# A change to a kernel

A Trainium2 kernel in raw Bass. Each change is traced through the code before it is run; then its result is given, and at the end why.

## The inputs

From the reference program:

~~~python
kernel_name = 'mk_xattn_ffn_d1_seqx_r8_0f091e'
~~~

The reference program's inputs, by name, type and shape:

~~~text
x: float32 [2, 512, 128]
ctx_1024: float32 [2, 77, 128]
mask_Bx1xSxS2_ik1: int32 [2, 1, 512, 77]
L0_xattn_Wv: float32 [8, 8]
L0_xattn_Wk: float32 [8, 8]
L0_xattn_Wq: float32 [8, 8]
L0_xattn_Wo: float32 [128, 128]
L0_xattn_bo: float32 [128]
L0_ffn_router_w: float32 [8, 128]
L0_ffn_w_fc: float32 [8, 512, 128]
L0_ffn_w_proj: float32 [8, 128, 512]
L0_ffn_shared_fc: float32 [512, 128]
L0_ffn_shared_proj: float32 [128, 512]
~~~

## The kernel

This version passes the check below. Parts that the changes do not touch are left out, as marked.

~~~python
from collections import namedtuple
from contextlib import ExitStack
import concourse.bass as bass
from concourse import mybir
F32 = mybir.dt.float32
F32R = mybir.dt.float32r
BF16 = mybir.dt.bfloat16
I32 = mybir.dt.int32
ALU = mybir.AluOpType
ACT = mybir.ActivationFunctionType
AX_X = mybir.AxisListType.X
P = 128
B, S, D = 2, 512, 128
NT = B * S // P
TB = S // P
H, HD = 16, 8
SK = 77
SKP = 80
UH = H // 2
JH = 4
NU = NT * 2
UPB = TB * 2
CH = UH * SKP // P
NE = 8
NN = NE + 1
FF = 512
FT = FF // P
BPN = B * FT
NB = NN * BPN
LAG = 6
LOOP = (3, 2)
TLAG = 3
PNR = 4
WARM = 9
EPS = 1e-5
MASKED = -1e20
SCALE = 1.0 / float(D) ** 0.5
SMALL = 3 * HD
Net = namedtuple("Net", "n half odd")
def net(n):
    return Net(n, n // 2, n % 2)
def following(m):
    return Net(m.n + 1, m.half + 1 if m.odd else m.half, 1 - m.odd)
def preceding(m):
    return Net(m.n - 1, m.half if m.odd else m.half - 1, 1 - m.odd)
def slot_of(m):
    return 1 - m.odd
def known(m):
    return isinstance(m.n, int)
UNITS = [(0, 0), (1, 0), (0, 1), (1, 1)] + [(n, h) for n in range(2, NN) for h in range(B)]
BLOCKS = [(net(n), h, f) for n, h in UNITS for f in range(FT)]
EARLY = 2 * BPN
def number(block):
    m, h, f = block
    if known(m):
        return UNITS.index((m.n, h)) * FT + f
    return BPN * m.n + FT * h + f
def back(block, d):
    m, h, f = block
    if known(m):
        return BLOCKS[number(block) - d]
    q = FT * h + f - d
    return (m, q // FT, q % FT) if q >= 0 else (preceding(m), (q + BPN) // FT, (q + BPN) % FT)
def place(block):
    m, h, f = block
    return number(block) % BPN if known(m) else FT * h + f
def on_pool(block):
    m, h, f = block
    return f == FT - 1 or (known(m) and m.n < 2 and f == 1)
def low_count(block):
    m, h, f = block
    if known(m):
        return sum(on_pool(b) == on_pool(block) for b in BLOCKS[:number(block) + 1])
    early = EARLY // FT
    if on_pool(block):
        return early + 2 * m.n + h + 1
    return 3 * (2 * m.n + h) + f + 1 - early
def xattn_moe(nc, x, ctx_t, mask, small, wo_r, bo, w_all, out):
    ctx = ExitStack()
    with ctx:
        def sb(name, shape, dt):
            return ctx.enter_context(nc.sbuf_tensor(name, shape, dt))
        def sem(name):
            return ctx.enter_context(nc.semaphore(name))
        root_dram = nc.dram_tensor("root_dram", (NE, B * S), F32).ap()
# ... lines 86 to 102 left out
        xn_hi = sb("xn_hi", [P, B, S], F32R)
        xn_lo = sb("xn_lo", [P, B, S], F32R)
# ... lines 105 to 108 left out
        hid_hi = shared[:, 0:BPN * S].rearrange("p (i s) -> p i s", i=BPN)
        hid_lo = shared[:, BPN * S:2 * BPN * S].rearrange("p (i s) -> p i s", i=BPN)
# ... lines 111 to 127 left out
        x2 = sb("x2", [P, NT, D], F32)
        xn2 = sb("xn2", [P, NT, D], F32)
        xn2_t = sb("xn2_t", [P, B, S], F32)
        x2_hi = sb("x2_hi", [P, B, S], F32R)
        x2_lo = sb("x2_lo", [P, B, S], F32R)
# ... lines 133 to 142 left out
        w_raw = sb("w_raw", [P, 2, 2 * FF], F32)
        w_hi = sb("w_hi", [P, 2, 2 * FF], F32R)
        w_lo = sb("w_lo", [P, 2, 2 * FF], F32R)
        root_b = sb("root_b", [P, 2, B, S], F32)
        xs = sb("xs", [P, B, S], F32)
        xs_hi = sb("xs_hi", [P, B, S], F32R)
        xs_lo = sb("xs_lo", [P, B, S], F32R)
# ... lines 150 to 153 left out
        ps = ctx.enter_context(nc.psum_tensor("ps", [P, 8, 512], F32))
        PROB_BANK = (4, 5)
        Y_BANK = (4, 5)
        PV_BANK, MISC_BANK = 6, 7
        ROOT_BANK = (6, 7)
        SPREAD_BANK = (5, 6)
        X_BANK = (6, 7, 4, 5)
# ... lines 161 to 177 left out
        score_done, max_done, sub_done, exp_done, sum_done, rec_done, norm_done = (sem(n) for n in (
            "score_done", "max_done", "sub_done", "exp_done", "sum_done", "rec_done", "norm_done"))
        pt_done, pt_read, pv_half, attn_read, proj_o = (sem(n) for n in (
            "pt_done", "pt_read", "pv_half", "attn_read", "proj_o"))
        x2_done, xt2_done, xn2_read, x2_hi_done, x2_lo_done = (sem(n) for n in (
            "x2_done", "xt2_done", "xn2_read", "x2_hi_done", "x2_lo_done"))
# ... lines 184 to 187 left out
        w_hi_done = [sem("w_hi_done_up"), sem("w_hi_done_down")]
        w_lo_done = [sem("w_lo_done_up"), sem("w_lo_done_down")]
        xs_first_done = sem("xs_first_done")
        xs_done, xs_hi_done, xs_lo_done = sem("xs_done"), sem("xs_hi_done"), sem("xs_lo_done")
        hid_lo_pool_done = sem("hid_lo_pool_done")
        up_done, relu_done, square_done, hid_hi_done, hid_lo_done, down_done = (sem(n) for n in (
            "up_done", "relu_done", "square_done", "hid_hi_done", "hid_lo_done", "down_done"))
        y_read, y_t_done, y_ready = sem("y_read"), sem("y_t_done"), sem("y_ready")
        def at_least(eng, s, n):
            if not isinstance(n, int) or n > 0:
                eng.wait_ge(s, n)
        def heads_of(bank):
            return ps[:, bank, 0:JH * SK].rearrange("p (j k) -> p j k", k=SK)
        def wait_low(eng, b):
            eng.wait_ge(hid_lo_pool_done if on_pool(b) else hid_lo_done, low_count(b))
        def part_of(part):
            return slice(part * FF, (part + 1) * FF)
        UP, DOWN = 0, 1
        def run_networks(eng, network):
            first, pairs = LOOP
            for n in range(2, first):
                network(net(n))
            with eng.Fori(0, pairs) as k:
                network(Net(2 * k + first, k + first // 2, 1))
                network(Net(2 * k + first + 1, k + first // 2 + 1, 0))
            for n in range(first + 2 * pairs, NN):
                network(net(n))
        block = ctx.enter_context(nc.Block())
        @block.sync
        def _(sp):
# ... lines 218 to 226 left out
            sp.dma_start(bo_sb[:, :], bo.partition_broadcast(P)).then_inc(bo_in, 16)
            def load_w(m, part):
                slot = slot_of(m)
                at_least(sp, w_lo_done[part], m.n - 1)
                sp.dma_start(w_raw[:, slot, part_of(part)], w_all[m.n, :, part_of(part)])\
                  .then_inc(w_in[slot][part], 16)
            def load_root(m, h):
                slot = slot_of(m)
                at_least(sp, xs_done, 2 * (m.n - 4) + h + 1)
                sp.dma_start(root_b[:, slot, h, :],
                             root_dram[m.n - 1, h * S:(h + 1) * S].partition_broadcast(P))\
                  .then_inc(root_in[slot][h], 16)
# ... lines 239 to 260 left out
        def _(pool):
            steps = [0]
            def link(ins):
                steps[0] += 1
                ins.then_inc(pool_step, 1)
                pool.wait_ge(pool_step, steps[0])
# ... lines 267 to 276 left out
            def root_inverse(i, which, g):
                pool.wait_ge(var_ready, i + 1)
                pool.tensor_tensor(rstd[:, which, g * TB:(g + 1) * TB], var_eps[:, which, g * TB:(g + 1) * TB],
                                   minus_half[:, :], ALU.pow).then_inc(rstd_ready, 1)
            def mask_to_bias(b):
                pool.wait_ge(mask_in[b], 16)
                pool.tensor_scalar(mask_bias[:, b * TB:(b + 1) * TB, :], mask_sb[:, b * TB:(b + 1) * TB, :],
                                   0.0, MASKED, ALU.is_equal, ALU.mult).then_inc(bias_ready, 1)
# ... lines 285 to 294 left out
            def normalise(k):
                pool.wait_ge(rec_done, k + 1)
                at_least(pool, pt_done, 2 * (k - PNR + 1))
                pool.tensor_tensor(prob_n[:, k % PNR, :, 0:SK], prob[:, k % 2, :, :],
                                   s_rec[:, k % 2, :].unsqueeze(2).broadcast_to([P, UH, SK]),
                                   ALU.mult).then_inc(norm_done, 1)
            def v_blocks(b):
                pool.wait_ge(kv_read, 2)
                pool.tensor_tensor(vblk_t[:, b, :, 0:SK], v_t[:, b, :].unsqueeze(1).broadcast_to([P, H, SK]),
                                   head_mask[:, :].unsqueeze(2).broadcast_to([P, H, SK]),
                                   ALU.mult).then_inc(vblk_t_ready, 1)
            def split_lo(m, part):
                slot, at = slot_of(m), part_of(part)
                pool.wait_ge(w_hi_done[part], m.n + 1)
                pool.tensor_tensor(w_lo[:, slot, at], w_raw[:, slot, at], w_hi[:, slot, at].bitcast(F32),
                                   ALU.subtract).then_inc(w_lo_done[part], 1)
            def key_blocks_low(half):
                pool.wait_ge(kq_split, 2)
                heads = slice(half * UH, half * UH + UH)
                pool.tensor_tensor(kblk_lo[:, 1, heads, :],
                                   kq_lo[:, 1, :].bitcast(F32).unsqueeze(1).broadcast_to([P, UH, SK]),
                                   head_mask[:, heads].unsqueeze(2).broadcast_to([P, UH, SK]), ALU.mult)\
                    .then_inc(kblk_lo1_ready, 1)
# ... lines 318 to 336 left out
            def roots(b):
                pool.wait_ge(top2_done, b + 1)
                link(pool.tensor_tensor(r_w[:, b, :, :], r_w[:, b, :, :], half[:, :, :], ALU.pow))
                link(pool.tensor_tensor(r_term[:, :, :, :], r_sel[:, b, :, :, :],
                                        r_w[:, b, :, :].unsqueeze(3).broadcast_to([P, 2, TB, NE]), ALU.mult))
                pool.tensor_tensor(root[:, b, :, :], r_term[:, 0, :, :], r_term[:, 1, :, :], ALU.add)\
                    .then_inc(root_done, 1)
                pool.wait_ge(root_done, b + 1)
            def scale_x(m, h):
                pool.wait_ge(root_in[slot_of(m)][h], 16 * m.half)
                pool.wait_ge(xs_lo_done, 2 * (m.n - 2) + h + 1)
                pool.tensor_tensor(xs[:, h, :], xn2_t[:, h, :], root_b[:, slot_of(m), h, :], ALU.mult)\
                    .then_inc(xs_done, 1)
            def hid_low(b):
                pool.wait_ge(hid_hi_done, number(b) + 1)
                pool.tensor_tensor(hid_lo[:, place(b), :], hid[:, b[2], :], hid_hi[:, place(b), :].bitcast(F32),
                                   ALU.subtract).then_inc(hid_lo_pool_done, 1)
            roots(0)
            root_inverse(3, 1, 1)
            for i in range(1, EARLY - 1, 2):
                hid_low(BLOCKS[i])
                if i == 7:
                    roots(1)
                if i == 11:
                    scale_x(net(2), 0)
                if i == 13:
                    split_lo(net(2), UP)
                    scale_x(net(2), 1)
            def network(m):
                last = known(m) and m.n == NN - 1
                if not last:
                    scale_x(following(m), 0)
                if not (known(m) and m.n == 2):
                    split_lo(m, DOWN)
                hid_low(back((m, 0, 0), 1))
                if known(m) and m.n == 2:
                    split_lo(m, DOWN)
                if not last:
                    split_lo(following(m), UP)
                    scale_x(following(m), 1)
                hid_low((m, 0, FT - 1))
# ... lines 378 to 380 left out
        def _(act):
# ... lines 382 to 384 left out
            act.wait_ge(kv_done, 1)
            act.activation(k_t[:, :], ps[:, PROB_BANK[0], 0:B * SK], ACT.Copy).then_inc(kv_read, 1)
            act.activation(v_t[:, :, :].rearrange("p b k -> p (b k)"),
                           ps[:, PROB_BANK[0], 256:256 + B * SK], ACT.Copy).then_inc(kv_read, 1)
            for t in range(TB):
                act.wait_ge(xt_done, t + 1)
                act.activation(xn_hi[:, 0, t * P:(t + 1) * P], ps[:, X_BANK[t], 0:P], ACT.Copy)\
                    .then_inc(xn_hi_done, 1)
            def exps(k):
                act.wait_ge(sub_done, k + 1)
                at_least(act, norm_done, k - 1)
                act.activation(prob[:, k % 2, :, :], s_sub[:, k % 2, :, :], ACT.Exp, scale=SCALE)\
                    .then_inc(exp_done, 1)
            def read_transposed(k):
                b, half, qt = k // UPB, k % UPB // TB, k % TB
                if b > 0:
                    act.wait_ge(pv_half, half + 1)
                at = 0
                for i, cnt in enumerate((3, CH - 3)):
                    act.wait_ge(pt_done, 2 * k + i + 1)
                    act.activation(prob_t[:, half, at:at + cnt, qt * P:(qt + 1) * P],
                                   ps[:, PROB_BANK[i], 0:cnt * P].rearrange("p (c q) -> p c q", q=P),
                                   ACT.Copy).then_inc(pt_read, 1)
                    at += cnt
            def read_attn(b):
                act.wait_ge(pv_half, 2 * b + 2)
                if b > 0:
                    act.wait_ge(proj_o, b)
                act.activation(attn_t[:, :], ps[:, PV_BANK, :], ACT.Copy).then_inc(attn_read, 1)
            def read_xn2(b):
                act.wait_ge(xt2_done, TB * (b + 1))
                act.activation(xn2_t[:, b, :], ps[:, MISC_BANK, :], ACT.Copy).then_inc(xn2_read, 1)
            def split_hi(m, part):
                slot, at = slot_of(m), part_of(part)
                act.wait_ge(w_in[slot][part], 16 * (m.half + 1))
                if not known(m) or m.n >= 2:
                    done = (up_done, down_done)[part]
                    act.wait_ge(done, number((net(0), 1, FT - 1)) + 1 if known(m) and m.n == 2 else BPN * (m.n - 1))
                act.activation(w_hi[:, slot, at], w_raw[:, slot, at], ACT.Copy).then_inc(w_hi_done[part], 1)
            def router_exp(b):
                act.wait_ge(logit_read, b + 1)
                act.activation(r_exp[:, b, :, :], r_exp[:, b, :, :], ACT.Exp).then_inc(rexp_done, 1)
            for k in range(NU + TLAG):
# ... lines 428 to 431 left out
                if k == 6:
                    act.wait_ge(xt_done, NT)
                    act.activation(xn_hi[:, 1, :], ps[:, PV_BANK, :], ACT.Copy).then_inc(xn_hi_done, 1)
                if 3 <= k < 8:
                    r = k - 3
# ... lines 437 to 441 left out
                    read_transposed(k - TLAG)
                if k in (8, 9, 10, 11):
                    split_hi(net((k - 8) // 2), k % 2)
                if k == 18:
                    read_xn2(0)
            def relu(b):
                i, f = number(b), b[2]
                act.wait_ge(up_done, i + 1)
                at_least(act, square_done, i - 1)
                act.activation(hid_r[:, f % 2, :], ps[:, f, :], ACT.Relu).then_inc(relu_done, 1)
            def square(b):
                i, f = number(b), b[2]
                act.wait_ge(relu_done, i + 1)
                if not isinstance(i, int) or i >= FT:
                    wait_low(act, back(b, FT))
                act.activation(hid[:, f, :], hid_r[:, f % 2, :], ACT.Square).then_inc(square_done, 1)
            def read_root(b):
                act.wait_ge(root_t_done, b + 1)
                act.activation(root_t[:, b, :], ps[0:TB * NE, ROOT_BANK[b], 0:P], ACT.Copy).then_inc(root_t_read, 1)
            router_exp(0)
            read_attn(1)
            for i in range(EARLY):
                relu(BLOCKS[i])
                if i > 0 and i != FT:
                    square(BLOCKS[i - 1])
                if i == FT - 1:
                    square(BLOCKS[i])
                    read_root(0)
                    read_xn2(1)
                    router_exp(1)
                if i == 11:
                    read_root(1)
                if i == 13:
                    split_hi(net(2), UP)
            def network(m):
                for h in range(B):
                    for f in range(FT):
                        relu((m, h, f))
                        square(back((m, h, f), 1))
                        if known(m) and m.n == 2 and (h, f) == (0, 3):
                            split_hi(m, DOWN)
                        if not (known(m) and m.n == NN - 1):
                            if (h, f) == (0, 1):
                                split_hi(following(m), UP)
                            if (h, f) == (B - 1, FT - 1):
                                split_hi(following(m), DOWN)
            run_networks(act, network)
            square(BLOCKS[NB - 1])
            for h in range(B):
                act.wait_ge(down_done, NB if h else NB - FT)
                act.activation(y_t[:, h, :], ps[:, Y_BANK[h], :], ACT.Copy).then_inc(y_read, 1)
        @block.vector
        def _(dve):
            steps = [0]
            def step(ins):
                steps[0] += 1
                ins.then_inc(dve_step, 1)
            def link(ins):
                step(ins)
                dve.wait_ge(dve_step, steps[0])
            def layer_norm_stats(which, src, g):
                for t in range(g * TB, (g + 1) * TB):
                    last = dve.bn_stats(stats[:, which, t, :], src[:, t, :])
                link(last)
                for t in range(g * TB, (g + 1) * TB):
                    last = dve.bn_aggr(mv[:, which, t, :], stats[:, which, t, :])
                link(last)
                dve.tensor_scalar(var_eps[:, which, g * TB:(g + 1) * TB], mv[:, which, g * TB:(g + 1) * TB, 1],
                                  EPS, None, ALU.add).then_inc(var_ready, 1)
            def layer_norm_apply(i, which, src, dst, g):
                dve.wait_ge(rstd_ready, i + 1)
                for t in range(g * TB, (g + 1) * TB):
                    dve.tensor_scalar(dst[:, t, :], src[:, t, :], mv[:, which, t, 0:1],
                                      rstd[:, which, t:t + 1], ALU.subtract, ALU.mult).then_inc(xn_ready, 1)
# ... lines 516 to 531 left out
            def key_blocks(dst, src, b, half, ready):
                heads = slice(half * UH, half * UH + UH)
                dve.tensor_tensor(dst[:, b, heads, :],
                                  src[:, b, :].bitcast(F32).unsqueeze(1).broadcast_to([P, UH, SK]),
                                  head_mask[:, heads].unsqueeze(2).broadcast_to([P, UH, SK]), ALU.mult)\
                    .then_inc(ready, 1)
# ... lines 538 to 544 left out
            def scores_max(k):
                dve.wait_ge(score_done, k + 1)
                dve.tensor_reduce(s_max[:, k % 2, :].rearrange("p (g j) -> p g j", j=JH),
                                  ps[:, 2 * (k % 2):2 * (k % 2) + 2, 0:JH * SK]
                                  .rearrange("p g (j k) -> p g j k", k=SK), AX_X, ALU.max)\
                    .then_inc(max_done, 1)
            def scores_sub(k):
                dve.wait_ge(max_done, k + 1)
                at_least(dve, exp_done, k - 1)
                dve.tensor_tensor(s_sub[:, k % 2, :, :].rearrange("p (g j) k -> p g j k", j=JH),
                                  ps[:, 2 * (k % 2):2 * (k % 2) + 2, 0:JH * SK]
                                  .rearrange("p g (j k) -> p g j k", k=SK),
                                  s_max[:, k % 2, :].rearrange("p (g j) -> p g j", j=JH).unsqueeze(3)
                                  .broadcast_to([P, 2, JH, SK]), ALU.subtract).then_inc(sub_done, 1)
            def probs_sum(k):
                dve.wait_ge(exp_done, k + 1)
                dve.tensor_reduce(s_sum[:, k % 2, :], prob[:, k % 2, :, :], AX_X, ALU.add).then_inc(sum_done, 1)
            def probs_rec(k):
                dve.wait_ge(sum_done, k + 1)
                at_least(dve, norm_done, k - 1)
                dve.reciprocal(s_rec[:, k % 2, :], s_sum[:, k % 2, :]).then_inc(rec_done, 1)
            def residual(b):
                dve.wait_ge(proj_o, b + 1)
                dve.wait_ge(xbo_ready, 1)
                dve.tensor_tensor(x2[:, b * TB:(b + 1) * TB, :],
                                  ps[:, MISC_BANK, :].rearrange("p (t d) -> p t d", d=D),
                                  x_bo[:, b * TB:(b + 1) * TB, :], ALU.add).then_inc(x2_done, 1)
                dve.wait_ge(x2_done, b + 1)
            def split_x2(b):
                dve.wait_ge(xn2_read, b + 1)
                dve.tensor_copy(x2_hi[:, b, :], xn2_t[:, b, :]).then_inc(x2_hi_done, 1)
                dve.wait_ge(x2_hi_done, b + 1)
                dve.tensor_tensor(x2_lo[:, b, :], xn2_t[:, b, :], x2_hi[:, b, :].bitcast(F32), ALU.subtract)\
                    .then_inc(x2_lo_done, 1)
            for k in range(NU + 1):
                if k < NU:
                    scores_max(k)
# ... lines 582 to 598 left out
                if k == 7:
                    dve.wait_ge(xn_hi_done, TB + 1)
                    dve.tensor_tensor(xn_lo[:, 1, :], ps[:, PV_BANK, :], xn_hi[:, 1, :].bitcast(F32),
                                      ALU.subtract).then_inc(xn_lo_done, 1)
                if k == 16:
                    residual(0)
                    layer_norm_stats(1, x2, 0)
                    layer_norm_apply(2, 1, x2, xn2, 0)
            split_x2(0)
            def router_sub(b):
                dve.wait_ge(logit_done, b + 1)
                logits = ps[:, (MISC_BANK, PV_BANK)[b], 0:TB * NE].rearrange("p (t e) -> p t e", e=NE)
                link(dve.tensor_reduce(r_s[:, 0, :], logits, AX_X, ALU.max))
                dve.tensor_tensor(r_exp[:, b, :, :], logits,
                                  r_s[:, 0, :].unsqueeze(2).broadcast_to([P, TB, NE]), ALU.subtract)\
                    .then_inc(logit_read, 1)
            def over_experts(a):
                return a.unsqueeze(2).broadcast_to([P, TB, NE])
            order = prio[:, :].unsqueeze(1).broadcast_to([P, TB, NE])
            def router_first(b):
                dve.wait_ge(rexp_done, b + 1)
                link(dve.tensor_reduce(r_s[:, 0, :], r_exp[:, b, :, :], AX_X, ALU.add))
                link(dve.reciprocal(r_s[:, 1, :], r_s[:, 0, :]))
                link(dve.tensor_tensor(r_p[:, :, :], r_exp[:, b, :, :], over_experts(r_s[:, 1, :]), ALU.mult))
                link(dve.tensor_reduce(r_s[:, 2, :], r_p[:, :, :], AX_X, ALU.max))
                link(dve.tensor_tensor(r_a[:, :, :], r_p[:, :, :], over_experts(r_s[:, 2, :]), ALU.is_equal))
                link(dve.tensor_tensor(r_a[:, :, :], r_a[:, :, :], order, ALU.mult))
                link(dve.tensor_reduce(r_s[:, 4, :], r_a[:, :, :], AX_X, ALU.max))
            def router_second(b):
                link(dve.tensor_tensor(r_sel[:, b, 0, :, :], r_a[:, :, :], over_experts(r_s[:, 4, :]), ALU.is_equal))
                link(dve.scalar_tensor_tensor(r_a[:, :, :], r_sel[:, b, 0, :, :], -2.0, r_p[:, :, :],
                                              ALU.mult, ALU.add))
                link(dve.tensor_reduce(r_s[:, 3, :], r_a[:, :, :], AX_X, ALU.max))
            def router_weight(b):
                step(dve.tensor_tensor(r_a[:, :, :], r_a[:, :, :], over_experts(r_s[:, 3, :]), ALU.is_equal))
                link(dve.tensor_tensor(r_s[:, 6, :], r_s[:, 2, :], r_s[:, 3, :], ALU.add))
                step(dve.tensor_tensor(r_a[:, :, :], r_a[:, :, :], order, ALU.mult))
                link(dve.tensor_scalar(r_s[:, 6, :], r_s[:, 6, :], 1e-9, None, ALU.max))
                step(dve.tensor_reduce(r_s[:, 5, :], r_a[:, :, :], AX_X, ALU.max))
                link(dve.reciprocal(r_s[:, 7, :], r_s[:, 6, :]))
                step(dve.tensor_tensor(r_sel[:, b, 1, :, :], r_a[:, :, :], over_experts(r_s[:, 5, :]), ALU.is_equal))
                dve.wait_ge(dve_step, steps[0])
                dve.tensor_tensor(r_w[:, b, :, :], r_s[:, 2:4, :],
                                  r_s[:, 7, :].unsqueeze(1).broadcast_to([P, 2, TB]), ALU.mult)\
                   .then_inc(top2_done, 1)
            def hid_high(b):
                i = number(b)
                dve.wait_ge(square_done, i + 1)
                at_least(dve, down_done, i - BPN + 1)
                dve.tensor_copy(hid_hi[:, place(b), :], hid[:, b[2], :]).then_inc(hid_hi_done, 1)
            def hid_low(b):
                dve.wait_ge(hid_hi_done, number(b) + 1)
                dve.tensor_tensor(hid_lo[:, place(b), :], hid[:, b[2], :], hid_hi[:, place(b), :].bitcast(F32),
                                  ALU.subtract).then_inc(hid_lo_done, 1)
            def split_xs(m, h):
                k = 2 * (m.n - 1) + h
                if known(m) and m.n == 1:
                    dve.wait_ge(xs_first_done, h + 1)
                else:
                    dve.wait_ge(xs_done, k - 1)
                    dve.wait_ge(up_done, number((net(1), h, FT - 1)) + 1 if known(m) and m.n == 2
                                else FT * (2 * m.n + h - 1))
                dve.tensor_copy(xs_hi[:, h, :], xs[:, h, :]).then_inc(xs_hi_done, 1)
                dve.wait_ge(xs_hi_done, k + 1)
                dve.tensor_tensor(xs_lo[:, h, :], xs[:, h, :], xs_hi[:, h, :].bitcast(F32), ALU.subtract)\
                    .then_inc(xs_lo_done, 1)
            def scale_x_first(h):
                dve.wait_ge(spread_done, h + 1)
                dve.tensor_tensor(xs[:, h, :], xn2_t[:, h, :], ps[:, SPREAD_BANK[h], :], ALU.mult)\
                    .then_inc(xs_first_done, 1)
                split_xs(net(1), h)
# ... lines 670 to 672 left out
            router_second(0)
            router_weight(0)
            residual(1)
            layer_norm_stats(1, x2, 1)
            scale_x_first(0)
            layer_norm_apply(3, 1, x2, xn2, 1)
            def hidden(b, prev):
                hid_high(b)
                if prev is not None and not on_pool(prev):
                    hid_low(prev)
            for i in range(EARLY):
                hidden(BLOCKS[i], BLOCKS[i - 1] if i else None)
                if i == 3:
                    split_x2(1)
                    router_sub(1)
                if i in (4, 5, 6):
                    (router_first, router_second, router_weight)[i - 4](1)
                if i == 10:
                    scale_x_first(1)
                if i == 13:
                    split_xs(net(2), 0)
            def network(m):
                for h in range(B):
                    for f in range(FT):
                        hidden((m, h, f), back((m, h, f), 1))
                        if known(m) and m.n == 2 and (h, f) == (0, 1):
                            split_xs(m, 1)
                        if f == FT - 1 and not (known(m) and m.n == NN - 1):
                            split_xs(following(m), h)
            run_networks(dve, network)
            for h in range(B):
                dve.wait_ge(y_t_done, h + 1)
                dve.tensor_tensor(y_out[:, h * TB:(h + 1) * TB, :],
                                  ps[:, (PV_BANK, MISC_BANK)[h], :].rearrange("p (t d) -> p t d", d=D),
                                  x2[:, h * TB:(h + 1) * TB, :], ALU.add).then_inc(y_ready, 1)
        @block.tensor
        def _(pe):
            def three(out_ap, w, wl, m, ml, start, stop):
                pe.matmul(out_ap, lhsT=w, rhs=m, start=start, stop=False)
                pe.matmul(out_ap, lhsT=w, rhs=ml, start=False, stop=False)
                return pe.matmul(out_ap, lhsT=wl, rhs=m, start=False, stop=stop)
# ... lines 714 to 718 left out
            def bd_of(i):
                return bd[:, i, :, :].rearrange("p h e -> p (h e)")
            pe.matmul(ps[:, PROB_BANK[0], 0:B * SK], lhsT=bd_of(0), rhs=ctx_sb[:, :], start=True, stop=True)
            pe.matmul(ps[:, PROB_BANK[0], 256:256 + B * SK], lhsT=bd_of(2), rhs=ctx_sb[:, :],
                      start=True, stop=True).then_inc(kv_done, 1)
            pe.wait_ge(kv_read, 1)
            pe.matmul(ps[:, PROB_BANK[1], 0:B * SK], lhsT=bd_of(1), rhs=k_t[:, :],
                      start=True, stop=True).then_inc(kq_done, 1)
            def transpose_x(i, src, g, bank, done):
                for t in range(TB):
                    pe.wait_ge(xn_ready, TB * i + t + 1)
                    pe.transpose(ps[:, bank, t * P:(t + 1) * P], src[:, g * TB + t, :], ident[:, :])\
                        .then_inc(done, 1)
# ... lines 732 to 766 left out
            def transpose_probs(k):
                pe.wait_ge(norm_done, k + 1)
                pe.wait_ge(const_ready, 3)
                at_least(pe, pt_read, 2 * k)
                rows = prob_n[:, k % PNR, :, :].rearrange("p h k -> p (h k)")
                for c in range(CH):
                    i, at = (0, c) if c < 3 else (1, c - 3)
                    ins = pe.transpose(ps[:, PROB_BANK[i], at * P:(at + 1) * P],
                                       rows[:, c * P:(c + 1) * P], ident[:, :])
                    if c in (2, CH - 1):
                        ins.then_inc(pt_done, 1)
            def pv(b, c):
                half = c // CH
                if c % CH == 0:
                    pe.wait_ge(pt_read, 2 * (UPB * b + TB * (half + 1)))
                    pe.wait_ge(vblk_ready, 5)
                    if b > 0 and c == 0:
                        pe.wait_ge(attn_read, b)
                ins = pe.matmul(ps[:, PV_BANK, :], lhsT=vblk[:, b * 2 * CH + c, :],
                                rhs=prob_t[:, half, c % CH, :], start=(c == 0), stop=(c == 2 * CH - 1))
                if c % CH == CH - 1:
                    ins.then_inc(pv_half, 1)
            def project_out(b):
                pe.wait_ge(attn_read, b + 1)
                if b == 0:
                    pe.wait_ge(wo_in, 16)
                    pe.wait_ge(vblk_ready, 5)
                else:
                    pe.wait_ge(logit_read, b)
                for t in range(TB):
                    last = pe.matmul(ps[:, MISC_BANK, t * P:(t + 1) * P], lhsT=attn_t[:, t * P:(t + 1) * P],
                                     rhs=wo_sb[:, 0:D], start=True, stop=True)
                last.then_inc(proj_o, 1)
# ... lines 800 to 835 left out
            def logits(b):
                pe.wait_ge(xn2_read, b + 1)
                if b == 1:
                    pe.wait_ge(root_t_read, 1)
                for t in range(TB):
                    last = pe.matmul(ps[:, (MISC_BANK, PV_BANK)[b], t * NE:(t + 1) * NE], lhsT=xn2_t[:, b, t * P:(t + 1) * P],
                                     rhs=wo_sb[:, D:D + NE], start=True, stop=True)
                last.then_inc(logit_done, 1)
            def transpose_root(b):
                pe.wait_ge(root_done, b + 1)
                if b == 0:
                    pe.wait_ge(attn_read, 2)
                else:
                    pe.wait_ge(xn2_read, 2)
                pe.transpose(ps[0:TB * NE, ROOT_BANK[b], 0:P], root[:, b, :, :].rearrange("p t e -> p (t e)"),
                             ident[:, :]).then_inc(root_t_done, 1)
            def spread_root(b):
                if b == 0:
                    pe.wait_ge(pt_read, 2 * NU)
                else:
                    pe.wait_ge(logit_read, 2)
                pe.wait_ge(root_done, b + 1)
                for t in range(TB):
                    last = pe.transpose(ps[:, SPREAD_BANK[b], t * P:(t + 1) * P],
                                        root[:, b, t, 0:1].broadcast_to([P, P]), ident[:, :])
                last.then_inc(spread_done, 1)
            def up(b):
                m, h, f = b
                i, slot = number(b), slot_of(m)
                first = known(m) and m.n == 0
                if isinstance(i, int) and i < FT:
                    pe.wait_ge(sub_done, NU - 1 + f // 2)
                at_least(pe, relu_done, i - FT + 1)
                if h == 0 and f == 0:
                    pe.wait_ge(w_lo_done[UP], m.n + 1)
                if f == 0:
                    if first:
                        pe.wait_ge(x2_lo_done, h + 1)
                    else:
                        pe.wait_ge(xs_lo_done, 2 * (m.n - 1) + h + 1)
                hi, lo = (x2_hi, x2_lo) if first else (xs_hi, xs_lo)
                w = slice(f * P, (f + 1) * P)
                three(ps[:, f, :], w_hi[:, slot, w], w_lo[:, slot, w], hi[:, h, :], lo[:, h, :], True, True)\
                    .then_inc(up_done, 1)
            def down(b):
                m, h, f = b
                slot, at = slot_of(m), place(b)
                if known(m) and m.n == 0 and f == 0:
                    if h == 0:
                        pe.wait_ge(pt_read, 2 * NU)
                    else:
                        pe.wait_ge(xs_first_done, 1)
                if h == 0 and f == 0:
                    pe.wait_ge(w_lo_done[DOWN], m.n + 1)
                wait_low(pe, b)
                w = slice(FF + f * P, FF + (f + 1) * P)
                three(ps[:, Y_BANK[h], :], w_hi[:, slot, w], w_lo[:, slot, w], hid_hi[:, at, :], hid_lo[:, at, :],
                      known(m) and m.n == 0 and f == 0, known(m) and m.n == NN - 1 and f == FT - 1)\
                    .then_inc(down_done, 1)
            pv(1, CH)
            logits(0)
            for c in range(CH + 1, 2 * CH):
                pv(1, c)
            for i in range(EARLY):
                up(BLOCKS[i])
                if i >= LAG:
                    down(BLOCKS[i - LAG])
                if i == 1:
                    project_out(1)
                if i == 3:
                    spread_root(0)
                    transpose_root(0)
                if i == 5:
                    pe.wait_ge(x2_done, 2)
                    transpose_x(3, xn2, 1, MISC_BANK, xt2_done)
                if i == 6:
                    logits(1)
                if i == 9:
                    spread_root(1)
                    transpose_root(1)
            def network(m):
                for h in range(B):
                    for f in range(FT):
                        up((m, h, f))
                        down(back((m, h, f), LAG))
# ... lines 921 to 929 left out
def kernel(x, ctx_1024, mask_Bx1xSxS2_ik1, L0_xattn_Wv, L0_xattn_Wk, L0_xattn_Wq, L0_xattn_Wo, L0_xattn_bo,
# ... lines 931 to 935 left out
    down = np.concatenate([np.asarray(L0_ffn_shared_proj)[None], np.asarray(L0_ffn_w_proj)])
    down = down.reshape(NN, D, FT, P).transpose(0, 3, 2, 1).reshape(NN, P, FF)
# ... lines 938 to 949 left out
    for name, a in arrays.items():
        arrays[name] = a = np.ascontiguousarray(a)
        args.append(nc.dram_tensor(name, a.shape, mybir.dt.from_np(a.dtype), kind="ExternalInput").ap())
    args.append(nc.dram_tensor("out", (B * S, D), F32, kind="ExternalOutput").ap())
# ... lines 954 to 957 left out
~~~

## The check

Each version is built for the chip and then run in the instruction-level simulator with its race detector on. The run must end, and the outputs must be finite and agree with the reference within bounds. A version can fail by a data race, a semaphore race, a deadlock, NaN or inf, wrong values, a read of memory that it has not written, or a refusal by the build. The simulator fills memory that was never written with NaN and refuses most reads of bytes that still belong to an earlier tile.

## Change 1, to the kernel above

~~~diff
--- before.py
+++ after.py
@@ -28,7 +28,7 @@
 BPN = B * FT
 NB = NN * BPN
 LAG = 6
-LOOP = (3, 2)
+LOOP = (4, 2)
 TLAG = 3
 PNR = 4
 WARM = 9
@@ -47,9 +47,9 @@
     return 1 - m.odd
 def known(m):
     return isinstance(m.n, int)
-UNITS = [(0, 0), (1, 0), (0, 1), (1, 1)] + [(n, h) for n in range(2, NN) for h in range(B)]
+UNITS = [(0, 0), (1, 0), (0, 1), (2, 0), (1, 1), (2, 1)] + [(n, h) for n in range(3, NN) for h in range(B)]
 BLOCKS = [(net(n), h, f) for n, h in UNITS for f in range(FT)]
-EARLY = 2 * BPN
+EARLY = 3 * BPN
 def number(block):
     m, h, f = block
     if known(m):
@@ -66,7 +66,7 @@
     return number(block) % BPN if known(m) else FT * h + f
 def on_pool(block):
     m, h, f = block
-    return f == FT - 1 or (known(m) and m.n < 2 and f == 1)
+    return f == FT - 1 or (known(m) and BPN * m.n < EARLY and f == 1)
 def low_count(block):
     m, h, f = block
     if known(m):
@@ -75,6 +75,8 @@
     if on_pool(block):
         return early + 2 * m.n + h + 1
     return 3 * (2 * m.n + h) + f + 1 - early
+def xs_number(m, h):
+    return 2 * h + m.n - 1 if known(m) and m.n < 3 else 2 * (m.n - 1) + h
 def xattn_moe(nc, x, ctx_t, mask, small, wo_r, bo, w_all, out):
     ctx = ExitStack()
     with ctx:
@@ -143,6 +145,8 @@
         w_raw = sb("w_raw", [P, 2, 2 * FF], F32)
         w_hi = sb("w_hi", [P, 2, 2 * FF], F32R)
         w_lo = sb("w_lo", [P, 2, 2 * FF], F32R)
+        w_hi_2 = xn_hi[:, :, :].rearrange("p b s -> p (b s)")
+        w_lo_2 = xn_lo[:, :, :].rearrange("p b s -> p (b s)")
         root_b = sb("root_b", [P, 2, B, S], F32)
         xs = sb("xs", [P, B, S], F32)
         xs_hi = sb("xs_hi", [P, B, S], F32R)
@@ -203,13 +207,17 @@
         def part_of(part):
             return slice(part * FF, (part + 1) * FF)
         UP, DOWN = 0, 1
+        def split_weights(m):
+            if known(m) and m.n == 2:
+                return w_hi_2, w_lo_2
+            return w_hi[:, slot_of(m), :], w_lo[:, slot_of(m), :]
         def run_networks(eng, network):
             first, pairs = LOOP
-            for n in range(2, first):
+            for n in range(3, first):
                 network(net(n))
             with eng.Fori(0, pairs) as k:
-                network(Net(2 * k + first, k + first // 2, 1))
-                network(Net(2 * k + first + 1, k + first // 2 + 1, 0))
+                network(Net(2 * k + first, k + first // 2, 0))
+                network(Net(2 * k + first + 1, k + first // 2, 1))
             for n in range(first + 2 * pairs, NN):
                 network(net(n))
         block = ctx.enter_context(nc.Block())
@@ -304,9 +312,10 @@
                                    head_mask[:, :].unsqueeze(2).broadcast_to([P, H, SK]),
                                    ALU.mult).then_inc(vblk_t_ready, 1)
             def split_lo(m, part):
-                slot, at = slot_of(m), part_of(part)
+                at = part_of(part)
+                hi, lo = split_weights(m)
                 pool.wait_ge(w_hi_done[part], m.n + 1)
-                pool.tensor_tensor(w_lo[:, slot, at], w_raw[:, slot, at], w_hi[:, slot, at].bitcast(F32),
+                pool.tensor_tensor(lo[:, at], w_raw[:, slot_of(m), at], hi[:, at].bitcast(F32),
                                    ALU.subtract).then_inc(w_lo_done[part], 1)
             def key_blocks_low(half):
                 pool.wait_ge(kq_split, 2)
@@ -344,32 +353,45 @@
                 pool.wait_ge(root_done, b + 1)
             def scale_x(m, h):
                 pool.wait_ge(root_in[slot_of(m)][h], 16 * m.half)
-                pool.wait_ge(xs_lo_done, 2 * (m.n - 2) + h + 1)
+                pool.wait_ge(xs_lo_done, xs_number(preceding(m), h) + 1)
                 pool.tensor_tensor(xs[:, h, :], xn2_t[:, h, :], root_b[:, slot_of(m), h, :], ALU.mult)\
                     .then_inc(xs_done, 1)
             def hid_low(b):
                 pool.wait_ge(hid_hi_done, number(b) + 1)
                 pool.tensor_tensor(hid_lo[:, place(b), :], hid[:, b[2], :], hid_hi[:, place(b), :].bitcast(F32),
                                    ALU.subtract).then_inc(hid_lo_pool_done, 1)
+            def x2_low(b):
+                pool.wait_ge(x2_hi_done, b + 1)
+                pool.tensor_tensor(x2_lo[:, b, :], xn2_t[:, b, :], x2_hi[:, b, :].bitcast(F32), ALU.subtract)\
+                    .then_inc(x2_lo_done, 1)
+            x2_low(0)
+            split_lo(net(2), UP)
+            split_lo(net(2), DOWN)
             roots(0)
             root_inverse(3, 1, 1)
             for i in range(1, EARLY - 1, 2):
                 hid_low(BLOCKS[i])
-                if i == 7:
+                if i == 3:
+                    scale_x(net(2), 0)
+                    x2_low(1)
+                if i == 9:
                     roots(1)
-                if i == 11:
-                    scale_x(net(2), 0)
-                if i == 13:
-                    split_lo(net(2), UP)
+                if i == 15:
                     scale_x(net(2), 1)
+                if i == 17:
+                    scale_x(net(3), 0)
+                if i == 19:
+                    split_lo(net(3), UP)
+            scale_x(net(3), 1)
             def network(m):
                 last = known(m) and m.n == NN - 1
+                early = known(m) and m.n == 3
                 if not last:
                     scale_x(following(m), 0)
-                if not (known(m) and m.n == 2):
+                if not early:
                     split_lo(m, DOWN)
                 hid_low(back((m, 0, 0), 1))
-                if known(m) and m.n == 2:
+                if early:
                     split_lo(m, DOWN)
                 if not last:
                     split_lo(following(m), UP)
@@ -414,13 +436,18 @@
             def read_xn2(b):
                 act.wait_ge(xt2_done, TB * (b + 1))
                 act.activation(xn2_t[:, b, :], ps[:, MISC_BANK, :], ACT.Copy).then_inc(xn2_read, 1)
+                act.wait_ge(xn2_read, b + 1)
+                act.activation(x2_hi[:, b, :], xn2_t[:, b, :], ACT.Copy).then_inc(x2_hi_done, 1)
             def split_hi(m, part):
                 slot, at = slot_of(m), part_of(part)
                 act.wait_ge(w_in[slot][part], 16 * (m.half + 1))
-                if not known(m) or m.n >= 2:
-                    done = (up_done, down_done)[part]
-                    act.wait_ge(done, number((net(0), 1, FT - 1)) + 1 if known(m) and m.n == 2 else BPN * (m.n - 1))
-                act.activation(w_hi[:, slot, at], w_raw[:, slot, at], ACT.Copy).then_inc(w_hi_done[part], 1)
+                if known(m) and m.n == 2:
+                    act.wait_ge(score_done, NU)
+                elif not known(m) or m.n > 2:
+                    before = preceding(preceding(m))
+                    act.wait_ge((up_done, down_done)[part], number((before, B - 1, FT - 1)) + 1)
+                act.activation(split_weights(m)[0][:, at], w_raw[:, slot, at], ACT.Copy)\
+                    .then_inc(w_hi_done[part], 1)
             def router_exp(b):
                 act.wait_ge(logit_read, b + 1)
                 act.activation(r_exp[:, b, :, :], r_exp[:, b, :, :], ACT.Exp).then_inc(rexp_done, 1)
@@ -442,6 +469,8 @@
                     read_transposed(k - TLAG)
                 if k in (8, 9, 10, 11):
                     split_hi(net((k - 8) // 2), k % 2)
+                if k in (16, 17):
+                    split_hi(net(2), k % 2)
                 if k == 18:
                     read_xn2(0)
             def relu(b):
@@ -462,23 +491,25 @@
             read_attn(1)
             for i in range(EARLY):
                 relu(BLOCKS[i])
-                if i > 0 and i != FT:
+                if i not in (0, 4, 8):
                     square(BLOCKS[i - 1])
-                if i == FT - 1:
+                if i in (3, 7):
                     square(BLOCKS[i])
+                if i == 3:
                     read_root(0)
+                if i == 7:
                     read_xn2(1)
                     router_exp(1)
-                if i == 11:
+                if i == 15:
                     read_root(1)
-                if i == 13:
-                    split_hi(net(2), UP)
+                if i == 20:
+                    split_hi(net(3), UP)
             def network(m):
                 for h in range(B):
                     for f in range(FT):
                         relu((m, h, f))
                         square(back((m, h, f), 1))
-                        if known(m) and m.n == 2 and (h, f) == (0, 3):
+                        if known(m) and m.n == 3 and (h, f) == (0, 3):
                             split_hi(m, DOWN)
                         if not (known(m) and m.n == NN - 1):
                             if (h, f) == (0, 1):
@@ -570,12 +601,6 @@
                                   ps[:, MISC_BANK, :].rearrange("p (t d) -> p t d", d=D),
                                   x_bo[:, b * TB:(b + 1) * TB, :], ALU.add).then_inc(x2_done, 1)
                 dve.wait_ge(x2_done, b + 1)
-            def split_x2(b):
-                dve.wait_ge(xn2_read, b + 1)
-                dve.tensor_copy(x2_hi[:, b, :], xn2_t[:, b, :]).then_inc(x2_hi_done, 1)
-                dve.wait_ge(x2_hi_done, b + 1)
-                dve.tensor_tensor(x2_lo[:, b, :], xn2_t[:, b, :], x2_hi[:, b, :].bitcast(F32), ALU.subtract)\
-                    .then_inc(x2_lo_done, 1)
             for k in range(NU + 1):
                 if k < NU:
                     scores_max(k)
@@ -604,7 +629,6 @@
                     residual(0)
                     layer_norm_stats(1, x2, 0)
                     layer_norm_apply(2, 1, x2, xn2, 0)
-            split_x2(0)
             def router_sub(b):
                 dve.wait_ge(logit_done, b + 1)
                 logits = ps[:, (MISC_BANK, PV_BANK)[b], 0:TB * NE].rearrange("p (t e) -> p t e", e=NE)
@@ -651,15 +675,13 @@
                 dve.tensor_tensor(hid_lo[:, place(b), :], hid[:, b[2], :], hid_hi[:, place(b), :].bitcast(F32),
                                   ALU.subtract).then_inc(hid_lo_done, 1)
             def split_xs(m, h):
-                k = 2 * (m.n - 1) + h
                 if known(m) and m.n == 1:
                     dve.wait_ge(xs_first_done, h + 1)
                 else:
-                    dve.wait_ge(xs_done, k - 1)
-                    dve.wait_ge(up_done, number((net(1), h, FT - 1)) + 1 if known(m) and m.n == 2
-                                else FT * (2 * m.n + h - 1))
+                    dve.wait_ge(xs_done, 2 * (m.n - 2) + h + 1)
+                    dve.wait_ge(up_done, number((preceding(m), h, FT - 1)) + 1)
                 dve.tensor_copy(xs_hi[:, h, :], xs[:, h, :]).then_inc(xs_hi_done, 1)
-                dve.wait_ge(xs_hi_done, k + 1)
+                dve.wait_ge(xs_hi_done, xs_number(m, h) + 1)
                 dve.tensor_tensor(xs_lo[:, h, :], xs[:, h, :], xs_hi[:, h, :].bitcast(F32), ALU.subtract)\
                     .then_inc(xs_lo_done, 1)
             def scale_x_first(h):
@@ -673,30 +695,34 @@
             router_second(0)
             router_weight(0)
             residual(1)
-            layer_norm_stats(1, x2, 1)
-            scale_x_first(0)
-            layer_norm_apply(3, 1, x2, xn2, 1)
             def hidden(b, prev):
                 hid_high(b)
                 if prev is not None and not on_pool(prev):
                     hid_low(prev)
             for i in range(EARLY):
                 hidden(BLOCKS[i], BLOCKS[i - 1] if i else None)
+                if i == 1:
+                    scale_x_first(0)
                 if i == 3:
-                    split_x2(1)
+                    layer_norm_stats(1, x2, 1)
+                    layer_norm_apply(3, 1, x2, xn2, 1)
+                if i == 7:
+                    split_xs(net(2), 0)
                     router_sub(1)
-                if i in (4, 5, 6):
-                    (router_first, router_second, router_weight)[i - 4](1)
-                if i == 10:
+                if i in (8, 9, 10):
+                    (router_first, router_second, router_weight)[i - 8](1)
+                if i == 14:
                     scale_x_first(1)
-                if i == 13:
-                    split_xs(net(2), 0)
+                if i == 19:
+                    split_xs(net(2), 1)
+                if i == 21:
+                    split_xs(net(3), 0)
+                if i == 23:
+                    split_xs(net(3), 1)
             def network(m):
                 for h in range(B):
                     for f in range(FT):
                         hidden((m, h, f), back((m, h, f), 1))
-                        if known(m) and m.n == 2 and (h, f) == (0, 1):
-                            split_xs(m, 1)
                         if f == FT - 1 and not (known(m) and m.n == NN - 1):
                             split_xs(following(m), h)
             run_networks(dve, network)
@@ -861,25 +887,27 @@
                 last.then_inc(spread_done, 1)
             def up(b):
                 m, h, f = b
-                i, slot = number(b), slot_of(m)
+                i = number(b)
                 first = known(m) and m.n == 0
                 if isinstance(i, int) and i < FT:
                     pe.wait_ge(sub_done, NU - 1 + f // 2)
                 at_least(pe, relu_done, i - FT + 1)
+                w_h, w_l = split_weights(m)
                 if h == 0 and f == 0:
                     pe.wait_ge(w_lo_done[UP], m.n + 1)
                 if f == 0:
                     if first:
                         pe.wait_ge(x2_lo_done, h + 1)
                     else:
-                        pe.wait_ge(xs_lo_done, 2 * (m.n - 1) + h + 1)
+                        pe.wait_ge(xs_lo_done, xs_number(m, h) + 1)
                 hi, lo = (x2_hi, x2_lo) if first else (xs_hi, xs_lo)
                 w = slice(f * P, (f + 1) * P)
-                three(ps[:, f, :], w_hi[:, slot, w], w_lo[:, slot, w], hi[:, h, :], lo[:, h, :], True, True)\
+                three(ps[:, f, :], w_h[:, w], w_l[:, w], hi[:, h, :], lo[:, h, :], True, True)\
                     .then_inc(up_done, 1)
             def down(b):
                 m, h, f = b
-                slot, at = slot_of(m), place(b)
+                at = place(b)
+                w_h, w_l = split_weights(m)
                 if known(m) and m.n == 0 and f == 0:
                     if h == 0:
                         pe.wait_ge(pt_read, 2 * NU)
@@ -889,7 +917,7 @@
                     pe.wait_ge(w_lo_done[DOWN], m.n + 1)
                 wait_low(pe, b)
                 w = slice(FF + f * P, FF + (f + 1) * P)
-                three(ps[:, Y_BANK[h], :], w_hi[:, slot, w], w_lo[:, slot, w], hid_hi[:, at, :], hid_lo[:, at, :],
+                three(ps[:, Y_BANK[h], :], w_h[:, w], w_l[:, w], hid_hi[:, at, :], hid_lo[:, at, :],
                       known(m) and m.n == 0 and f == 0, known(m) and m.n == NN - 1 and f == FT - 1)\
                     .then_inc(down_done, 1)
             pv(1, CH)
@@ -898,19 +926,22 @@
                 pv(1, c)
             for i in range(EARLY):
                 up(BLOCKS[i])
-                if i >= LAG:
-                    down(BLOCKS[i - LAG])
                 if i == 1:
                     project_out(1)
                 if i == 3:
                     spread_root(0)
                     transpose_root(0)
-                if i == 5:
+                    down(BLOCKS[0])
+                if i in (4, 5):
+                    down(BLOCKS[i - 3])
+                if i == 7:
                     pe.wait_ge(x2_done, 2)
                     transpose_x(3, xn2, 1, MISC_BANK, xt2_done)
-                if i == 6:
+                    down(BLOCKS[3])
                     logits(1)
-                if i == 9:
+                if i >= 10:
+                    down(BLOCKS[i - LAG])
+                if i == 14:
                     spread_root(1)
                     transpose_root(1)
             def network(m):
~~~

### Trace

1. The diff, hunk by hunk.
   - Constants: `LOOP` becomes (4, 2), `UNITS` is reordered, `EARLY` becomes 24. `on_pool` now covers net 2 at f == 1. `xs_number` is new.
   - `w_hi_2`/`w_lo_2` are views of `xn_hi`/`xn_lo`, chosen by `split_weights`. `run_networks` starts at net 3, and its pairs are even then odd.
   - Pool: `split_lo` and `scale_x` are re-indexed, `x2_low` is new, and the early schedule moves.
   - ACT: `read_xn2` also writes `x2_hi`. `split_hi(net(2))` moves to k = 16 and 17. The exceptions in the `square` schedule change.
   - DVE: `split_x2` is removed, and `split_xs`, the layer norm and the router steps move inside the early loop.
   - PE: weights come from `split_weights`, the `xs_lo_done` count is new, and `down`, the transposes and the logits move.

2. Block numbers. Blocks 0-3 are (0,0), 4-7 (1,0), 8-11 (0,1), 12-15 (2,0), 16-19 (1,1), 20-23 (2,1). From 24 on, the number is 8n+4h+f, so `place` agrees with the symbolic form. The first symbolic net is 4, `Net(2k+4, k+2, 0)`, followed by `Net(2k+5, k+2, 1)`. Halves and parity are right, and 4..7 then 8 completes the nine.

3. Views. `xn_hi` is [P, 2, 512], so 1024 columns, equal to 2*FF. Could w_hi_2 overwrite data still being read? `act.wait_ge(score_done, NU)` with NU = 16 follows the last score. The score matmuls themselves are left out (partly left out: kernel, scores). Pool's `w_lo_2` write follows `w_hi_done[part] >= 3`. ACT wrote `exps(15)`, which needs sub_done 16, so score 16 should exist by then. Nothing printed is against it.

4. Is the net 2 weight loaded by then? `split_hi` waits for w_in[1][part] >= 32. The order in which SP issues `load_w` and `load_root` is left out, as is whether SP uses `run_networks`, so nothing is concluded about it.

5. x2 split. ACT writes `x2_hi` after waiting on its own `xn2_read`, and Pool's `x2_low` waits for `x2_hi_done`. PE waits for `x2_lo_done >= h + 1`. The removed DVE block's waits are replaced. ACT writing F32R into SBUF is the form already used for `w_hi`.

6. First trips, i = 0..7.
   - DVE i = 1 waits for spread_done 1. PE issues it at i = 3, after up(3), with no relu wait for i < 4. It needs root_done 1, which Pool's `roots(0)` gives before `root_inverse(3,1,1)`.
   - `root_inverse` waits for var_ready 4, which DVE gives at i = 3 after hid_high(3). ACT supplies square(3) at i = 3 without needing up(4), through `if i in (3, 7): square(BLOCKS[i])`.
   - PE down(0) needs hid_lo_done 1, issued on DVE at i = 1 before `scale_x_first(0)`. PE up(4) needs xs_lo_done 1, which `scale_x_first(0)` gives. Pool hid_low(1) follows for down(1).

   These close.

7. Trips 7 and 8. PE i = 7 transposes `xn2` into bank 7 after x2_done 2, and ACT reads it at i = 7 after square(7). square(7) needs only low(3), which Pool does before `scale_x(net(2), 0)`. Pool's `x2_low(1)` then lets up(8) go. DVE at i = 7 needs square_done 8, given by the same exception. logits(1) into bank 6 waits for root_t_read 1. This closes, provided the root load of net 2, h = 0 comes, which rests on left-out SP lines.

8. `xs_lo_done` order on DVE: (1,0) at i = 1 makes 1, (2,0) at i = 7 makes 2, (1,1) at i = 14 makes 3, (2,1) at i = 19 makes 4, (3,0) at i = 21 makes 5, (3,1) at i = 23 makes 6. `xs_number` gives 0, 1, 2, 3, 4, 5, so the numbering agrees.

9. Is each split reachable before the `up` that needs it?
   - up(12) needs 2. DVE i = 7 needs square(7), so it is reachable.
   - up(16) needs 3. DVE i = 14 needs square(14), which ACT issues at i = 15 after relu(15), hence after up(15). spread_root(1) is at PE i = 14, before up(15). Its root_done 2 comes from Pool i = 9 after DVE i = 10. Reachable.

10. up(20) is block (2,1,0). With f == 0 it executes `pe.wait_ge(xs_lo_done, xs_number(m, h) + 1)` = 2*1 + 2 - 1 + 1 = 4. The fourth increment is DVE's `if i == 19: split_xs(net(2), 1)`, written after `hidden(BLOCKS[19], ...)`. That call begins with hid_high(19): `dve.wait_ge(square_done, i + 1)`, so square_done >= 20. Where does ACT issue square(19)? The loop is `relu(BLOCKS[i])`, then `if i not in (0, 4, 8): square(BLOCKS[i - 1])`. The immediate square is only `if i in (3, 7)`. So square(19) comes at i = 20, behind relu(20), and relu(20) waits `up_done >= 21`, which is up(20).

11. Can any edge of that ring be met otherwise? `xs_lo_done` is incremented only by `split_xs`. Before i = 19, DVE has issued it three times, so the value is 3. `square_done` stands at 19 after square(18) at ACT i = 19. `up_done` stands at 20. ACT, VectorE and GpSimd queues are strict FIFO and matmuls stay in program order (the Trainium skill, TensorE page), so none can step over its wait. PE waits for DVE, DVE for ACT and ACT for PE.

12. Remaining places. `split_xs(net(3), 0)` at i = 21 needs square(21), at ACT i = 22 after up(22), while its consumer is up(24). `split_xs(net(3), 1)` at i = 23 needs square(23), after relu(24), while its consumer is up(28). Both are free of the ring. PE's `down` order is 0 at i = 3, 1 and 2 at i = 4 and 5, 3 at i = 7, then 4..17, and network(3) continues at 18. The Y banks start on (0,0,0) and (0,1,0) in order. `split_hi(net(3), UP)` needs up_done 20, already met by then.

13. Weighing. The ring at block 20 holds on every schedule: up(20), relu(20), square(19), hid_high(19), split_xs(net 2, h 1), then up(20) again. The unseen SP order could only stall the kernel earlier, with the same kind of failure. No printed race precedes it. The forecast is that the run stops with PE, ACT and DVE waiting on one another near block 20.

Verdict before the run: it deadlocks (chance of passing: 3 in 100).

### Result

The version deadlocked.

~~~text
DeadlockException: Deadlock detected!
simulate(): machine quiescent with 43 timeline(s) still parked — deadlock:
  core 0 I-1463: parked on SemWait { wait: SyncWait { sync_type: semaphore, id: 180, ant_name: Some("square_done"), wait_mode: sem_ge_imm, wait_value: Some(20), wait_reg: None }, receive_overhead_ns: 11 }
  core 0 I-2369: parked on SemWait { wait: SyncWait { sync_type: semaphore, id: 176, ant_name: Some("xs_lo_done"), wait_mode: sem_ge_imm, wait_value: Some(4), wait_reg: None }, receive_overhead_ns: 29 }
~~~

## Trying a fix

Steps 10 and 11 found this ring: the parked `square_done` 20 is VectorE's wait in `hid_high(BLOCKS[19])`, and `xs_lo_done` 4 is TensorE's in `up(20)`. The split must precede `hidden(19)` yet follow `up(19)`; trip 18 supplies both, without touching ScalarE's order.

~~~diff
--- before.py
+++ after.py
@@ -714,5 +714,5 @@
                 if i == 14:
                     scale_x_first(1)
-                if i == 19:
+                if i == 18:
                     split_xs(net(2), 1)
                 if i == 21:
~~~

At trip 18 the split needs `square_done` 19, `xs_done` 2 and `up_done` 20, none of which needs `up(20)`. Its own `up_done` wait still protects net 1's operands, and the increment order of `xs_lo_done` stays the same. Splits at trips 21 and 23 feed `up(24)` and `up(28)`, so they close. The remaining risk is a second fault after block 20, above all in the left-out load order on the sync engine. Chance of passing: 82 in 100.

The patched version passed the check.

The run confirms that moving the split to trip 18 breaks the ring and that no second fault shows behind it; the patched version was not run on a chip. The patch cures the fault and keeps the wait on `up_done`. "The split must precede `hidden(19)`" is too strong: issuing square(19) in ACT's trip 19, by adding 19 to `if i in (3, 7)` and 20 to `(0, 4, 8)`, should also break the ring (not run).

## Why change 1 failed

Before the change, DVE issued this split at `(h, f) == (0, 1)` of net 2, trip 17, behind square(17) and so behind up(18), while its consumer was up(20). The slack covered ACT's lag of one trip.

The rule is from the code: a wait whose increment stands behind it in a ring never ends. The TensorE page gives strict FIFO for ScalarE and VectorE and program order for matmuls, so a chip would hang too.

The trace in hindsight. The forecast was right. Steps 10 and 11 decided it.

Step 7 is false in "square(7) needs only low(3)": `act.wait_ge(relu_done, i + 1)` also asks for 8. That wait closes, so nothing follows.

Step 4's weight load and step 7's root load rested on left-out SP lines. Step 3's "score 16 should exist by then" was a guess from the left-out place of `exps`. Step 13's "could only stall the kernel earlier" was a guess as well.

The parked wait for `xs_lo_done` shows that the loads needed up to block 19 arrived. The patched version passed, so the later loads arrive too. It keeps the `w_hi_2` and `w_lo_2` views, so the simulator accepts them.

To carry over. When blocks are reordered on several in-order engines, take each wait and check that its increment does not stand, through the engines' program order and other waits, behind work that itself needs that wait, on the same block or a later one. Include trips where one engine's step lags a trip, as square(19) does behind relu(20).
